# A change to a kernel

A Trainium2 kernel in Tile. Each change is traced through the code before it is run; then its result is given, and at the end why.

## The kernel

This version passes the check below. Parts that the changes do not touch are left out, as marked.

~~~python
from contextlib import ExitStack
import concourse.bass as bass
import concourse.tile as tile
from concourse import mybir
from concourse.bass import ds
from concourse.masks import make_identity, make_upper_triangular
from concourse._compat import with_exitstack
F32 = mybir.dt.float32
BF16 = mybir.dt.bfloat16
I32 = mybir.dt.int32
AF = mybir.ActivationFunctionType
ALU = mybir.AluOpType
AX = mybir.AxisListType
PSUM = bass.MemoryType.PSUM
DRAM = bass.MemoryType.DRAM
P = 128
CW = 512
TPC = CW // P
TR = 256
# ... lines 20 to 22 left out
def kernel_body(ctx: ExitStack, tc: tile.TileContext, out: bass.AP, **a):
    nc = tc.nc
    x, adj, adjT = a["x"], a["adj"], a["adjT"]
    N, D = x.shape
    DB = D // P
    NT = N // P
    NC = N // CW
# ... lines 30 to 34 left out
    E0 = a["L0_ffn_gate_w"].shape[2]
# ... lines 36 to 40 left out
    small = ctx.enter_context(tc.tile_pool(name="small", bufs=3))
# ... lines 42 to 44 left out
    mhalf = const.tile([P, NT // 2], F32, name="mhalf")
    nc.gpsimd.memset(mhalf, -0.5)
    cmax = const.tile([1, NC], F32, name="cmax")
    x1d = [dram.tile([CW, D], F32, name=f"x1d{c}") for c in range(NC)]
    def load(pool, src, name, eng=None):
        t = pool.tile(list(src.shape), F32, name=name)
        (eng or nc.sync).dma_start(t, src)
# ... lines 52 to 56 left out
    def layernorm(src, dst):
        T = src.shape[1]
        st = small.tile([P, T, 6], F32, name="ln_st")
        mv = small.tile([P, T, 2], F32, name="ln_mv")
        rs = small.tile([P, T], F32, name="ln_rs")
        for t in range(T):
            nc.vector.bn_stats(st[:, t, :], src[:, t, :])
            nc.vector.bn_aggr(mv[:, t, :], st[:, t, :])
        nc.vector.tensor_scalar(rs, mv[:, :, 1], EPS, None, ALU.add)
        nc.gpsimd.tensor_tensor(rs, rs, mhalf[:, :T], ALU.pow)
        for t in range(T):
            nc.vector.tensor_scalar(
                dst[:, t, :], src[:, t, :], mv[:, t, 0:1], rs[:, t:t + 1],
                ALU.subtract, ALU.mult,
            )
    def transpose_chunk(psum, tag, src, evac):
        for k in range(DB):
            ps = psum.tile([P, CW], F32, name="ps_tr", tag=tag)
            for t in range(TPC):
                nc.tensor.transpose(ps[:, t * P:(t + 1) * P], src[:, t, k * P:(k + 1) * P], ident)
            evac(k, ps)
    def router(ps, bias_b, E, rev, renorm, oh, wv, pool):
        T = ps.shape[1]
        lg = pool.tile([P, T, E], F32, name=f"rt_lg{T}")
        nc.vector.tensor_tensor(lg, ps, bias_b.unsqueeze(1).to_broadcast([P, T, E]), ALU.add)
        sh = [P, T, E]
        red = pool.tile([P, T, 6], F32, name=f"rt_red{T}")
# ... lines 84 to 90 left out
        p = pool.tile(sh, F32, name=f"rt_p{T}")
# ... lines 92 to 112 left out
    def layer_T(psum, tag, xT, w, func, bias, dst, kb, mb):
        for m in range(mb):
            ps = psum.tile([P, CW], F32, name="ps_lt", tag=tag)
            for k in range(kb):
                nc.tensor.matmul(
                    ps, w[:, k, m * P:(m + 1) * P], xT[:, k, :], start=(k == 0), stop=(k == kb - 1)
                )
            nc.scalar.activation(dst[:, m, :], ps, func, bias=bias[:, m:m + 1])
    def after(later, earlier):
# ... lines 122 to 128 stand in the diff
            self.E, self.pool, self.name, self.T = E, pool, name, batches
            self.t0 = [sum(batches[:b]) for b in range(len(batches))]
            self.K = 2 * N // TR + E - 1
            self.C = self.K * TR // P
# ... lines 133 to 138 stand in the diff
            self.ys = dram.tile([2 * N + self.K * TR, D], F32, name=f"{name}_ys")
            self.count = pool.tile([P, 1, E], F32, name=f"{name}_count")
            self.start()
            self.sent = []
            self.oh = []
            for b, T in enumerate(batches):
                t = pool.tile([P, 2 * T + 1, E], BF16, name=f"{name}_oh{b}")
                nc.gpsimd.memset(t[:, :1, :], 0.0)
                self.oh.append(t)
            self.rev = pool.tile([P, max(batches), E], F32, name=f"{name}_rev")
            nc.vector.tensor_scalar(
                self.rev, iota[:, :E].unsqueeze(1).to_broadcast([P, max(batches), E]),
                -1.0, float(E), ALU.mult, ALU.add,
            )
            self.group = pool.tile([P, NT, 2], BF16, name=f"{name}_group")
            for i in range(2):
                nc.vector.tensor_scalar(
                    self.group[:, :, i], iota[:, :NT], float(i * NT), None, ALU.add
                )
        def start(self):
            nc.gpsimd.memset(self.count, 0.0)
        def choose(self, b, logits, bias_b, renorm, pool):
            T, t0 = self.T[b], self.t0[b]
            hots = self.oh[b][:, 1:, :].rearrange("p (t i) e -> p t i e", i=2)
            router(
# ... lines 164 to 170 stand in the diff
            nc.tensor.matmul(
                ps[:, :G * E], tri, oh[:, 1:, :].rearrange("p g e -> p e g"),
                start=True, stop=True,
            )
            nc.tensor.matmul(
                tot[:, :(G + 1) * E], ones, oh.rearrange("p g e -> p e g"), start=True, stop=True
            )
            flat = pool.tile([P, E * (G + 1)], F32, name=f"pl_at{G}")
            at = flat.rearrange("p (e g) -> p e g", e=E)
            nc.vector.tensor_tensor_scan(
                flat, onesf[:, :1].to_broadcast([P, E * (G + 1)]), tot[:, :(G + 1) * E], 0.0,
# ... lines 182 to 187 left out
            nc.vector.tensor_tensor(at, at, from_.to_broadcast([P, E, G + 1]), ALU.add)
            nc.vector.tensor_copy(self.count, at[:, :, G:].rearrange("p e o -> p o e"))
            one = at[:, :, :G]
            nc.vector.tensor_tensor(
                one, one, ps[:, :G * E].rearrange("p (e g) -> p e g", e=E), ALU.add
            )
            row = pool.tile([P, G], F32, name=f"pl_row{G}")
            rowi = pool.tile([P, G], I32, name=f"pl_rowi{G}")
            loi = pool.tile([P, G], I32, name=f"pl_loi{G}")
            nc.vector.tensor_tensor(
                one, one, oh[:, 1:, :].rearrange("p g e -> p e g"), ALU.mult
            )
            nc.vector.tensor_reduce(row, one.rearrange("p e g -> p g e"), AX.X, ALU.add)
            nc.vector.tensor_copy(rowi, row)
            nc.vector.tensor_scalar(loi, rowi, P - 1, None, ALU.bitwise_and)
# ... lines 203 to 211 stand in the diff
                    row[:, g:g + S].unsqueeze(2).to_broadcast([P, S, P]), ALU.is_equal,
                )
        def tables(self, psum, tp, biases):
            E, K, C, name = self.E, self.K, self.C, self.name
            nt = small.tile([P, E], F32, name="tb_nt", bufs=1)
            nti = small.tile([P, E], I32, name="tb_nti", bufs=1)
            ct = small.tile([P, 1, E], F32, name="tb_ct", bufs=1)
            base = small.tile([P, 1, E], F32, name="tb_base", bufs=1)
            nc.vector.tensor_scalar(nt, self.count[:, 0, :], float(TR - 1), None, ALU.add)
            nc.vector.tensor_copy(nti, nt)
            nc.vector.tensor_scalar(nti, nti, TR.bit_length() - 1, None, ALU.arith_shift_right)
# ... lines 223 to 225 left out
            nc.vector.tensor_scalar(base, base, float(TR // P), None, ALU.mult)
            self.tiles = self.pool.tile([1, 1], I32, name=f"{name}_tiles")
            nc.vector.tensor_copy(self.tiles, ct[0:1, 0, E - 1:E])
            ps = psum.tile([P, CW], F32, name="ps_inv", tag="pl")
            group = self.group.rearrange("p t i -> p (t i)")
            shift = tp.tile([P, 2 * NT], F32, name="tb_shift", bufs=1)
            for b, T in enumerate(self.T):
                g0, G = 2 * self.t0[b], 2 * T
                one = tp.tile([P, G, E], F32, name=f"tb_one{G}")
                nc.vector.tensor_tensor(
                    one, self.oh[b][:, 1:, :], base.to_broadcast([P, G, E]), ALU.mult
                )
                nc.vector.tensor_reduce(shift[:, g0:g0 + G], one, AX.X, ALU.add)
            nc.vector.tensor_tensor(shift, shift, self.hi, ALU.add)
            S = 2 * TPC
            for g0 in range(0, 2 * NT, S):
                eq = tp.tile([P, 2, S, C], BF16, name="tb_eq", bufs=3)
                hot = tp.tile([P, S, C], BF16, name="tb_hot", bufs=3)
                nc.vector.tensor_tensor(
                    hot, iota[:, :C].unsqueeze(1).to_broadcast([P, S, C]),
                    shift[:, g0:g0 + S].unsqueeze(2).to_broadcast([P, S, C]), ALU.is_equal,
                )
                nc.scalar.activation(eq[:, 0], hot, AF.Identity, scale=part1)
                nc.vector.tensor_tensor(
                    eq[:, 1], hot, group[:, g0:g0 + S].unsqueeze(2).to_broadcast([P, S, C]),
                    ALU.mult,
                )
                for g in range(S):
                    nc.tensor.matmul(
                        ps[:, :2 * C], self.lo[:, g0 + g, :], eq[:, :, g, :],
                        start=(g0 + g == 0), stop=(g0 + g == 2 * NT - 1),
# ... lines 257 to 273 left out
            tok = tp.tile([P, C], F32, name="tb_tok", bufs=1)
            nc.vector.tensor_copy(inv, ps[:, :2 * C].rearrange("p (a c) -> p a c", a=2))
            nc.vector.tensor_copy(grp, inv[:, 1, :])
            nc.vector.tensor_scalar(grp, grp, NT - 1, None, ALU.bitwise_and)
# ... lines 278 to 292 stand in the diff
                tok, inv[:, 1, :], float(P), inv[:, 0, :], ALU.mult, ALU.add
            )
            nc.vector.tensor_scalar(tok, tok, -1.0, None, ALU.add)
            nc.vector.tensor_scalar(no, inv[:, 0, :], 0.0, None, ALU.is_equal)
            nc.vector.tensor_scalar(inv[:, 1, :], iota[:, :C], float(P), part1, ALU.mult, ALU.add)
            nc.vector.tensor_scalar(inv[:, 1, :], inv[:, 1, :], float(2 * N), None, ALU.add)
            nc.vector.tensor_tensor(no, no, inv[:, 1, :], ALU.mult)
            nc.vector.tensor_tensor(tok, tok, no, ALU.add)
            nc.vector.tensor_copy(self.dst, tok)
            return out
        def fetch(self, k, xk):
            for j in range(TR // P):
                c = k * (TR // P) + j
                nc.gpsimd.indirect_dma_start(
                    out=xk[:, j, :], out_offset=None, in_=self.xd[:, :],
                    in_offset=bass.IndirectOffsetOnAxis(ap=self.src[:, c:c + 1], axis=0),
                )
        def put(self, k, yk):
            for j in range(TR // P):
                c = k * (TR // P) + j
# ... lines 313 to 317 left out
                for o in self.sent[-3:]:
                    tc.declare_no_dep(s_.ins, o.ins, reason="distinct rows")
                if len(self.sent) > 3:
                    after(s_, self.sent[-4])
                self.sent.append(s_)
        def expert(self, k):
            return nc.values_load(
                self.exps[0:1, k:k + 1], engines=[mybir.EngineType.SP],
                min_val=0, max_val=self.E - 1,
# ... lines 327 to 334 stand in the diff
        def prepare(self, b):
            dp, E = self.dp, self.dp.E
            xn = self.pool.tile([P, TPC, D], F32, name="xn_r")
            layernorm(self.source[:, b * TPC:(b + 1) * TPC, :], xn)
            xT = self.pool.tile([P, DB, CW], F32, name="xnT_r", tag="fm", bufs=self.fm)
            nc.sync.dma_start(tokens(dp.xd, b), xn)
            transpose_chunk(
                self.psum, self.tags[0], xn, lambda k, ps: nc.scalar.copy(xT[:, k, :], ps)
            )
            xT = self.hidden(xT)
            ps_l = self.ps[b] = self.psum.tile([P, CW], F32, name="ps_rt", tag=self.tags[1])
            for t in range(TPC):
                nc.tensor.matmul(
                    ps_l[:, t * E:(t + 1) * E], xT[:, 0, t * P:(t + 1) * P], self.w[:, 0, :],
                    start=True, stop=True,
                )
        def choose(self, b):
# ... lines 352 to 358 stand in the diff
            ps = ps_o.tile([P, 2, D], F32, name="ps_y")
            for j in range(2):
                for m in range(kb_out):
                    nc.tensor.matmul(
# ... lines 363 to 367 left out
            dp.put(k, yk)
        def layer(w, xT, mb, func, bias, name):
            hT = pool.tile([P, mb, TR], F32, name=name)
            for mm in range(mb // 2):
                ps = ps_h.tile([P, 2, TR], F32, name="ps_h")
# ... lines 373 to 381 left out
        def tile_of(k, prev):
            e = dp.expert(k)
            xk = pool.tile([P, 2, D], F32, name="xk", bufs=4)
            dp.fetch(k, xk)
            ws = []
            for n, (src, shape) in enumerate(weights):
                w = pool.tile(shape, F32, name=f"wk{n}", bufs=3)
                nc.sync.dma_start(w, src(e))
                ws.append(w)
            bk = pool.tile([P, D], F32, name="bk", bufs=3)
            nc.sync.dma_start(bk, bias_out[ds(e, 1), :].to_broadcast([P, D]))
            ps = ps_t.tile([P, DB, TR], F32, name="ps_xt")
# ... lines 394 to 398 left out
            hT = pool.tile([P, DB, TR], F32, name="xkT")
            nc.vector.tensor_copy(hT, ps)
            for n, (mb, func, bias) in enumerate(layers):
                hT = layer(ws[n], hT, mb, func, bias[:, :, k:k + 1], f"hk{n}")
                if n == 0 and prev is not None:
                    finish(*prev)
            return k, ws[-1], bk, hT
        def run(first, last):
            prev = None
            for k in range(first, last):
                prev = tile_of(k, prev)
# ... lines 410 to 420 stand in the diff
            yg.append(pool.tile([P, TPC, D], F32, name="yg", bufs=3))
            ld = nc.sync.dma_start(yg[i], tokens(dp.ys, i * NC + c))
            for o in dp.sent[-4:]:
                after(ld, o)
        for t in range(TPC):
            s_ = c * TPC + t
            for i in range(2):
                nc.vector.scalar_tensor_tensor(
                    dst[:, s_, :], yg[i][:, t, :], dp.wv[:, s_, i:i + 1], (src, dst)[i][:, s_, :],
                    ALU.mult, ALU.add,
                )
    r0 = ctx.enter_context(tc.tile_pool(name="route0", bufs=1))
    big = ctx.enter_context(tc.tile_pool(name="big", bufs=1))
    gn = big.tile([P, NT, D], F32, name="gn")
    xl = gn
    onehots = gn[:, :NT // 2, :].bitcast(BF16).rearrange("p a (b c) -> p (a b) c", c=P)
    early = ExitStack()
    ra = early.enter_context(tc.tile_pool(name="route0a", bufs=1, side="right"))
    with ExitStack() as s1:
        wp = s1.enter_context(tc.tile_pool(name="w_gnn0", bufs=1))
        w1p = s1.enter_context(tc.tile_pool(name="work1", bufs=1))
        w2p = s1.enter_context(tc.tile_pool(name="work2", bufs=2))
        adp = s1.enter_context(tc.tile_pool(name="adj0", bufs=3))
        ps_y = s1.enter_context(tc.tile_pool(name="ps_y", bufs=2, space=PSUM, reuse_waits="tile"))
        ps_pt = s1.enter_context(tc.tile_pool(name="ps_pt", bufs=1, space=PSUM, reuse_waits="tile"))
        ps_a = s1.enter_context(tc.tile_pool(name="ps_a", bufs=2, space=PSUM, reuse_waits="tile"))
        ps_m = s1.enter_context(tc.tile_pool(name="ps_m", bufs=1, space=PSUM, reuse_waits="tile"))
        for c in range(NC):
# ... lines 449 to 473 left out
        iota = const.tile([P, P], F32, name="iota")
        nc.vector.tensor_tensor_scan(iota, onesf, onesf, -1.0, ALU.mult, ALU.add)
        part1 = const.tile([P, 1], F32, name="part1")
        nc.vector.tensor_reduce(part1, tri, AX.X, ALU.add)
# ... lines 478 to 484 stand in the diff
        lgs = r0.tile([P, NT, E0], F32, name="lgs")
        carry = wp.tile([P, MB, KC - 1], F32, name="carry")
        state = wp.tile([P, MB, NS], F32, name="state")
        dD = wp.tile([P, MB, P], F32, name="dD")
# ... lines 489 to 497 left out
        H = MB // 2
        GS = NS // 2
        STEPS = H * 2 * GS
# ... lines 501 to 508 left out
        def propagation(c):
            halves = psts[c] = []
            for r0 in range(c * CW, c * CW + CW, HW):
                pt = ps_pt.tile([P, DB, HW], F32, name="pt", tag="pt")
                for j4 in range(NT // 4):
                    at = adp.tile([P, 4, HW], F32, name="at")
                    nc.sync.dma_start(
                        at,
                        adjT[j4 * 4 * P:(j4 + 1) * 4 * P, r0:r0 + HW].rearrange(
# ... lines 518 to 520 left out
                    for jj in range(4):
                        j = 4 * j4 + jj
                        for k in range(DB):
                            nc.tensor.matmul(
                                pt[:, k, :], xl[:, j, k * P:(k + 1) * P], at[:, jj, :],
                                start=(j == 0 and k == 0), stop=(j == NT - 1 and k == DB - 1),
# ... lines 527 to 529 left out
                nc.scalar.copy(pts, pt)
                halves.append(pts)
                yield
        class Front:
# ... lines 534 to 544 left out
            EARLY = {
                10: ["stats 0", "stats 1", "root"], 27: ["soft 0"], 29: ["soft 1"],
                30: ["soft 2"], 31: ["soft 3"],
            }
            def __init__(self, c):
                self.c = c
                self.pts = psts.pop(c)
                self.h = w1p.tile([P, TPC, D], F32, name="h", tag="h")
                self.st = small.tile([P, TPC, 6], F32, name="ln_st")
                self.mv = small.tile([P, TPC, 2], F32, name="ln_mv")
                self.rs = small.tile([P, TPC], F32, name="ln_rs")
                self.nm = small.tile([P, TPC], F32, name="ln_nm")
                self.ps, self.psy = {}, {}
# ... lines 558 to 561 left out
            def psum(self, key, shape=(P, CW)):
# ... lines 563 to 567 left out
            def do_gcn(self, hh):
                ps = self.psum(("gcn", hh), (P, 2, D))
# ... lines 570 to 575 left out
            def do_biased(self, hh):
                hs = self.h[:, 2 * hh:2 * hh + 2, :]
                nc.vector.tensor_tensor(
                    hs, self.ps.pop(("gcn", hh)), gcn_b.unsqueeze(1).to_broadcast([P, 2, D]),
# ... lines 580 to 598 left out
            def do_turn(self, k):
                ps = self.psum(("turn", k))
# ... lines 601 to 604 left out
            def do_turned(self, k):
                if k == 0:
                    self.hT = w1p.tile([P, DB, CW], F32, name="hT", tag="hT")
                nc.scalar.activation(
                    self.hT[:, k, :], self.ps.pop(("turn", k)), AF.Identity,
                    bias=ln_b[:, k:k + 1], scale=ln_g[:, k:k + 1],
                )
            def do_xz(self, m):
                if m == 0:
                    self.xc = w1p.tile([P, MB, KC - 1 + CW], F32, name="xc", tag="tmp")
                    self.us = w2p.tile([P, MB, CW], F32, name="us")
                    nc.scalar.copy(self.xc[:, :, :KC - 1], carry)
                ps = self.psum(("xz", m))
# ... lines 618 to 622 left out
            def do_in(self, m):
                if m < MB:
                    nc.scalar.copy(self.xc[:, m, KC - 1:], self.ps[("xz", m)])
                    if m == MB - 1:
                        nc.scalar.copy(carry, self.xc[:, :, CW:])
                else:
                    if m == MB:
                        self.zs = w1p.tile([P, MB, CW], F32, name="zs")
                    nc.scalar.copy(self.zs[:, m - MB, :], self.ps.pop(("xz", m)))
# ... lines 632 to 637 left out
            def do_silu(self, i):
# ... lines 639 to 641 left out
                for m in range(i * H, i * H + H):
                    nc.scalar.activation(
                        self.us[:, m, :], self.ps.pop(("xz", m)), AF.Silu,
                        bias=conv_b[:, m:m + 1],
                    )
            def do_project(self, half):
                if half == 0:
                    self.psum(("dbc", 0))
# ... lines 650 to 655 left out
            def do_scatter(self):
                self.dbc = w1p.tile([W, CW], F32, name="dbc")
                nc.scalar.copy(self.dbc, self.ps.pop(("dbc", 0))[:W, :])
                self.bcd = dram.tile([2 * NS, CW], F32, name=f"bcd{self.c}")
                nc.sync.dma_start(self.bcd, self.dbc[R:W, :])
            def do_dt(self, m):
# ... lines 662 to 665 left out
                nc.tensor.matmul(
                    self.psum(("dt", m)), w_dt[:, m * P:(m + 1) * P], self.dbc[:R, :],
                    start=True, stop=True,
                )
            def do_abs(self, m):
                ps = self.ps.pop(("dt", m))
# ... lines 672 to 702 left out
            nc.sync.dma_start(yd, fronts[c].us)
            return yd
        class Tail:
            def __init__(self, c, hh, kept=None):
# ... lines 707 to 714 stand in the diff
                        tails[1].fetch()
                    if not tails[0].todo:
                        tails.pop(0)
            def fetch(self):
                self.xr = w2p.tile([P, 2, D], F32, name="xr")
                rows = tokens(x, self.c)[:, 2 * self.hh:2 * self.hh + 2, :]
                nc.sync.dma_start(self.xr, rows)
                if self.kept is None:
                    self.y = fronts[self.c].us[:, :, self.hh * HW:(self.hh + 1) * HW]
                else:
                    self.y = adp.tile([P, 4, HW], F32, name="at")
                    nc.sync.dma_start(self.y, self.kept[:, :, self.hh * HW:(self.hh + 1) * HW])
            def product(self, j):
                if self.xr is None:
# ... lines 729 to 736 left out
                nc.tensor.matmul(self.ps[:, j, :], ident, self.xr[:, j, :], start=False, stop=True)
            def put(self):
                s0 = self.c * TPC + 2 * self.hh
                for j in range(2):
                    nc.scalar.activation(
                        self.xr[:, j, :], self.ps[:, j, :], AF.Identity,
                        accum_out=sums[:, s0 + j:s0 + j + 1],
# ... lines 744 to 749 stand in the diff
                for j in range(2):
                    nc.scalar.activation(
                        self.ps[:, j, :], self.ps[:, j, :], AF.Square,
                        bias=nmean[:, s0 + j:s0 + j + 1], accum_out=ssq[:, s0 + j:s0 + j + 1],
                    )
        class Norm:
            def __init__(self, c):
                self.c = c
            @staticmethod
            def root(s0, n):
                nc.vector.tensor_scalar(
                    dev[:, s0:s0 + n], ssq[:, s0:s0 + n], 1.0 / D, EPS, ALU.mult, ALU.add
                )
                nc.gpsimd.tensor_tensor(
                    dev[:, s0:s0 + n], dev[:, s0:s0 + n], mhalf[:, :n], ALU.pow
                )
            @staticmethod
            def shift(s0, n):
                nc.vector.tensor_tensor(
                    shift0[:, s0:s0 + n], nmean[:, s0:s0 + n], dev[:, s0:s0 + n], ALU.mult
                )
# ... lines 771 to 773 left out
            def normal(self):
# ... lines 775 to 780 left out
                nc.sync.dma_start(tokens(dp.xd, self.c), self.x)
            def turn(self):
                self.ps = []
                for k in range(DB):
# ... lines 785 to 789 left out
                    self.ps.append(ps)
            def logits(self):
                xT = w1p.tile([P, DB, CW], F32, name="xnT0", tag="tmp")
                for k in range(DB):
                    nc.scalar.copy(xT[:, k, :], self.ps[k])
                ps = ps_m.tile([P, TPC, E0], F32, name="ps_lg", tag="m2")
                for t in range(TPC):
                    for k in range(DB):
                        nc.tensor.matmul(
                            ps[:, t, :], xT[:, k, t * P:(t + 1) * P], gate_w[:, k, :],
                            start=(k == 0), stop=(k == DB - 1),
                        )
# ... lines 802 to 814 stand in the diff
                self.xr = []
                for hh in range(2):
                    t = w2p.tile([P, 2, D], F32, name="xr")
                    nc.sync.dma_start(t, tokens(x, NC - 1)[:, 2 * hh:2 * hh + 2, :])
                    self.xr.append(t)
            def first(self, hh):
# ... lines 821 to 825 left out
                for j in range(2):
                    nc.tensor.matmul(
                        self.ps[hh][:, j, :], ident, self.xr[hh][:, j, :],
# ... lines 829 to 839 left out
            def norm(self):
                c = NC - 1
                mv = small.tile([P, TPC, 2], F32, name="ln_mv")
                st = small.tile([P, TPC, 6], F32, name="ln_st")
                xn, xT = [], []
                ps_l = ps_m.tile([P, TPC, E0], F32, name="ps_lg", tag="m2")
                for hh in range(2):
                    t0, s0 = 2 * hh, c * TPC + 2 * hh
                    for j in range(2):
                        nc.vector.bn_stats(st[:, t0 + j, :], self.ps[hh][:, j, :])
                        nc.vector.bn_aggr(mv[:, t0 + j, :], st[:, t0 + j, :])
                    rs = dev[:, s0:s0 + 2]
                    nc.vector.tensor_scalar(rs, mv[:, t0:t0 + 2, 1], EPS, None, ALU.add)
                    nc.gpsimd.tensor_tensor(rs, rs, mhalf[:, :2], ALU.pow)
                    nc.vector.scalar_tensor_tensor(
                        shift0[:, s0:s0 + 2], mv[:, t0:t0 + 2, 0], -1.0, rs, ALU.mult, ALU.mult
                    )
                    xn = adp.tile([P, 4, HW], F32, name="at")
                    for j in range(2):
                        nc.scalar.activation(
                            xn[:, j, :], self.ps[hh][:, j, :], AF.Identity,
                            bias=shift0[:, s0 + j:s0 + j + 1], scale=dev[:, s0 + j:s0 + j + 1],
                        )
                    nc.sync.dma_start(tokens(dp.xd, c)[:, t0:t0 + 2, :], xn[:, :2, :])
# ... lines 864 to 872 left out
                    nc.scalar.copy(xT, ps_t)
                    for j in range(2):
                        for k in range(DB):
                            nc.tensor.matmul(
# ... lines 877 to 885 stand in the diff
            def __init__(self, c, i):
                self.c, self.i = c, i
                self.half, r = divmod(i, 2 * GS)
# ... lines 889 to 895 stand in the diff
                    self.cb = w2p.tile([P, 2, CW], F32, name="cb")
                    for t, r0 in ((self.bb, 2 * self.g), (self.cb, NS + 2 * self.g)):
                        nc.sync.dma_start(t, self.f.bcd[r0:r0 + 2, :].partition_broadcast(P))
                else:
# ... lines 900 to 918 left out
            def product(self):
                nc.scalar.copy(
# ... lines 921 to 924 left out
            def pair(self):
                if self.paired:
# ... lines 927 to 929 left out
            def total(self):
                f, m = self.f, self.m
                if self.g == 0:
                    f.psy[m] = ps_y.tile([P, CW], F32, name="psy", tag="psy")
                    nc.tensor.matmul(
                        f.psy[m], dD[:, m, :], f.us[:, m, :], start=True, stop=False
                    )
                last = 0 if self.paired else 1
                for j in range(last + 1):
                    nc.tensor.matmul(
                        f.psy[m], ident, self.hc[:, j, :],
                        start=False, stop=(self.g == GS - 1 and j == last),
                    )
            def gate(self):
                f, m = self.f, self.m
                if self.g == GS - 1:
                    u = f.us[:, m, :]
                    nc.vector.tensor_tensor(u, f.psy.pop(m), f.zs[:, m, :], ALU.mult)
# ... lines 948 to 950 left out
        }):
            pe, dve = [PE_STEP] * STEPS, [DVE_STEP] * STEPS
            for i, names in [*Front.PLAN.items(), *Front.EARLY.items()]:
                for name in names:
                    pe[i % STEPS] += PE_COST.get(name.split()[0], 0.0)
                    dve[i % STEPS] += DVE_COST.get(name.split()[0], 0.0)
            pieces = [0] * STEPS
            for _ in range(2 * NT + 2):
                i = min(range(STEPS), key=lambda i: pe[i] - PE_RATIO * dve[i])
# ... lines 960 to 966 left out
            advance(NT + 1)
            fr = Front(0)
            fr.do_gcn(0)
            advance(NT + 1)
            fr.do_gcn(1)
            prop, left = propagation(1), 2 * NT + 2 - late
            for i in range(9, STEPS):
                fr.at(i, Front.EARLY)
                fr.at(i)
                k = min(FILL.get(i, 0), left)
# ... lines 977 to 983 stand in the diff
                    cur = Step(0, 0)
                    cur.inputs(None)
                    das = [cur.decay(0), cur.decay(1)]
                steps.append(cur)
                if i == 5 and c > 0:
                    if c < NC - 1:
                        kept[c - 1] = keep_gated(c - 1)
                    else:
                        tails.extend(Tail(c - 1, hh) for hh in range(2))
                if i == 8 and c == NC - 2:
                    tails.extend(Tail(k, hh, kept[k]) for k in range(c) for hh in range(2))
                if i == 8:
                    fr = Front(c + 1) if c + 1 < NC else None
                    prop = propagation(c + 2) if c + 2 < NC else iter(())
                if i == STEPS - 1 and fr is not None:
                    fr.at(i, Front.EARLY)
                nxt = Step(*divmod(n + 1, STEPS)) if n + 1 < NC * STEPS else None
                if nxt is not None:
                    nxt.inputs(cur)
                if n > 0:
                    steps[n - 1].pair()
                old, das = das, []
                for j in range(2):
                    cur.scan(j, old[j])
                    if nxt is not None:
                        das.append(nxt.decay(j))
                if 7 < i < STEPS - 1 and fr is not None:
                    fr.at(i, Front.EARLY)
# ... lines 1012 to 1021 stand in the diff
                    fr.at(i)
                Tail.step(tails)
                if c == NC - 1:
                    for piece in NPIECES.get(i, ()):
                        piece()
                    if i == 24:
                        last = Last()
                    elif i in (29, 30):
                        last.first(i - 29)
# ... lines 1031 to 1046 stand in the diff
    wp = ctx.enter_context(tc.tile_pool(name="w_ffn0", bufs=1, reuse_waits="tile"))
    with ExitStack() as s2:
        with ExitStack() as st:
            tp = st.enter_context(tc.tile_pool(name="tiles0", bufs=2, reuse_waits="tile"))
# ... lines 1051 to 1058 stand in the diff
            for c in range(NC):
                nc.sync.dma_start(x2[:, c * TPC:(c + 1) * TPC, :], tokens(x1d[c], 0))
            b_gcn = load(keep, a["L1_gnn_b_gcn"], "b_gcn")
            b_gcn_b = load_bcast(keep, a["L1_gnn_b_gcn_row"], "b_gcn_b")
            w_proj = load(wp, a["L1_gnn_W_proj"], "w_proj")
            b_proj = load(wp, a["L1_gnn_b_proj"], "b_proj")
            w_gcn = load(wp, a["L1_gnn_W_gcn"], "w_gcn")
            expert_tiles(
                dp,
                [st.enter_context(tc.tile_pool(name=n, bufs=f, space=PSUM, reuse_waits="tile"))
# ... lines 1069 to 1078 left out
        keep1 = ctx.enter_context(tc.tile_pool(name="keep1", bufs=1, reuse_waits="tile"))
        x3 = keep1.tile([P, NT, D], F32, name="x3")
        rw1 = load(keep1, a["L1_ffn_router_w1"], "rw1")
        rb1 = load(keep1, a["L1_ffn_router_b1"], "rb1")
        rw2 = load(keep1, a["L1_ffn_router_w2"].rearrange("p (k e) -> p k e", k=1), "rw2")
        rb2 = load_bcast(keep1, a["L1_ffn_router_b2"], "rb2")
# ... lines 1085 to 1096 stand in the diff
        ps_m = s2.enter_context(tc.tile_pool(name="ps_m1", bufs=4, space=PSUM, reuse_waits="tile"))
        def node_features(c):
            xn = wk.tile([P, TPC, D], F32, name="xn", tag="xn_r")
            layernorm(x2[:, c * TPC:(c + 1) * TPC, :], xn)
            xT = wk.tile([P, DB, CW], F32, name="xnT2", tag="fm", bufs=4)
            transpose_chunk(ps_m, "m", xn, lambda k, ps: nc.scalar.copy(xT[:, k, :], ps))
            h2 = wk.tile([P, DB, CW], F32, name="h2", tag="fm", bufs=4)
            layer_T(ps_m, "m", xT, w_proj, AF.Tanh, b_proj, h2, DB, DB)
            for hh in range(TPC // 2):
# ... lines 1106 to 1113 left out
                t0 = c * TPC + 2 * hh
                nc.scalar.copy(gn[:, t0:t0 + 2, :], ps)
        def propagate1(c, before):
            pf = ps_f.tile([P, DB, CW], F32, name="pf")
            cnt = wk.tile([P, 2, CW], BF16, name="cnt", bufs=1)
            for j2 in range(NT // 2):
# ... lines 1120 to 1135 left out
                for jj in range(2):
                    j = 2 * j2 + jj
                    for k in range(DB):
                        nc.tensor.matmul(
                            pf[:, k, :], gn[:, j, k * P:(k + 1) * P], f[:, jj, :],
                            start=(j == 0), stop=(j == NT - 1),
# ... lines 1142 to 1146 left out
            fT = wk.tile([P, DB, CW], F32, name="fT", tag="fm", bufs=4)
            for k in range(DB):
                nc.scalar.activation(fT[:, k, :], pf[:, k, :], AF.Relu, bias=b_gcn[:, k:k + 1])
            for hh in range(TPC // 2):
# ... lines 1151 to 1157 left out
                t0 = c * TPC + 2 * hh
                nc.vector.tensor_tensor(x3[:, t0:t0 + 2, :], ps, x2[:, t0:t0 + 2, :], ALU.add)
        def features_of(j2):
            if j2 % (TPC // 2) == 0:
                c = j2 // (TPC // 2)
                combine(dp, wk, c, x2, x2)
                node_features(c)
        early = route1(wk, ps_m, ("m", "m", "m"), 4)
        def route_of(c):
            def step(j2):
                if j2 == 2:
                    early.prepare(c)
                elif j2 == 6:
                    early.choose(c)
            return step
        for c in range(NC):
            propagate1(c, route_of(c - 1) if c > 0 else features_of)
    most = small.tile([1, 1], F32, name="most", bufs=1)
    mosti = small.tile([1, 1], I32, name="mosti", bufs=1)
    nc.vector.tensor_reduce(most, cmax, AX.X, ALU.max)
    nc.vector.tensor_copy(mosti, most)
    many = nc.values_load(mosti[0:1, 0:1], min_val=0, max_val=N)
    with ExitStack() as s3:
        gp = s3.enter_context(tc.tile_pool(name="topk", bufs=1))
        ps_t = s3.enter_context(tc.tile_pool(name="ps_t", bufs=2, space=PSUM, reuse_waits="tile"))
        ps_m = s3.enter_context(tc.tile_pool(name="ps_m2", bufs=1, space=PSUM, reuse_waits="tile"))
        with tc.If(many > TOPK):
            with tc.For_i(0, NT, 1) as i:
                f = gp.tile([P, N], F32, name="f_all")
# ... lines 1187 to 1190 left out
                one = gp.tile([P, N], BF16, name="one_all")
                nc.gpsimd.memset(one, 1.0)
                eq = gp.tile([P, N], BF16, name="eq")
                pre = gp.tile([P, N], F32, name="pre")
# ... lines 1195 to 1218 left out
                for j4 in range(NT // 4):
# ... lines 1220 to 1224 left out
                    nc.scalar.copy(fT, ps)
                    for jj in range(4):
                        j = 4 * j4 + jj
                        nc.tensor.matmul(
                            pr, fT[:, jj, :], gn[:, j, :], start=(j == 0), stop=(j == NT - 1)
                        )
                row = gp.tile([P, D], F32, name="row")
                xrow = gp.tile([P, D], F32, name="xrow")
                nc.sync.dma_start(xrow, x2[:, ds(i, 1), :].rearrange("p o d -> p (o d)"))
                nc.vector.tensor_tensor(row, pr, b_gcn_b, ALU.add)
                nc.vector.tensor_scalar(row, row, 0.0, None, ALU.max)
                nc.vector.tensor_tensor(row, row, xrow, ALU.add)
                nc.sync.dma_start(x3[:, ds(i, 1), :].rearrange("p o d -> p (o d)"), row)
            dp1.start()
            again = route1(gp, ps_t, ("ps_ta", "ps_ta", "ps_ta"), 1)
            for c in range(NC - 1):
                again.prepare(c)
                again.choose(c)
    with ExitStack() as s4:
        with ExitStack() as st:
            tp = st.enter_context(tc.tile_pool(name="tiles1", bufs=2, reuse_waits="tile"))
            with ExitStack() as sr:
                rp = sr.enter_context(tc.tile_pool(name="route1", bufs=2, reuse_waits="tile"))
                ps_r = sr.enter_context(tc.tile_pool(name="ps_r1", bufs=2, space=PSUM, reuse_waits="tile"))
                rt = route1(rp, ps_r, ("tr", "rt", "pl"), 1)
                rt.prepare(NC - 1)
                rt.choose(NC - 1)
                b1k, b2k = dp1.tables(ps_r, rp, [eb1, eb2])
            expert_tiles(
                dp1,
                [st.enter_context(tc.tile_pool(name=n, bufs=f, space=PSUM, reuse_waits="tile"))
# ... lines 1256 to 1265 left out
        for c in range(NC):
            combine(dp1, op, c, x3, x3)
            nc.sync.dma_start(tokens(out, c), x3[:, c * TPC:(c + 1) * TPC, :])
def _lay_out(inputs):
# ... lines 1270 to 1273 left out
    def rows(w):
# ... lines 1275 to 1323 left out
~~~

## The check

Each version is built for the chip and then run in the instruction-level simulator with its race detector on. The run must end, and the outputs must be finite and agree with the reference within bounds. A version can fail by a data race, a semaphore race, a deadlock, NaN or inf, wrong values, a read of memory that it has not written, or a refusal by the build. The simulator fills memory that was never written with NaN and refuses most reads of bytes that still belong to an earlier tile. Tile gives a tile its slot at its first write; tiles of one tag take their slots in the order in which the code first writes them, while other ready work may be reordered; a deadlock over slots is found when the kernel is built.

## Change 1, to the kernel above

~~~diff
--- before.py
+++ after.py
@@ -122,7 +122,7 @@
         tc.add_manual_dep(
             later.ins, earlier.ins.name,
             mybir.DependencyInfo(mybir.DependencyClass.Sync, mybir.DependencyReason.DATA),
-            reason="rows written by several transfers",
+            reason="order",
         )
     class Dispatch:
         def __init__(self, pool, E, name, batches):
@@ -133,6 +133,7 @@
             self.wv = pool.tile([P, NT, 2], F32, name=f"{name}_wv")
             self.hi = pool.tile([P, 2 * NT], F32, name=f"{name}_hi")
             self.lo = None
+            self.row = {}
             self.src = pool.tile([P, self.C], I32, name=f"{name}_src")
             self.dst = pool.tile([P, self.C], I32, name=f"{name}_dst")
             self.xd = dram.tile([N, D], F32, name=f"{name}_xd")
@@ -164,7 +165,7 @@
                 logits, bias_b, self.E, self.rev[:, :T, :], renorm, hots,
                 self.wv[:, t0:t0 + T, :], pool,
             )
-        def place(self, b, psum, tag, pool, lo_pool):
+        def place(self, b, psum, tag, pool):
             E, G, g0 = self.E, 2 * self.T[b], 2 * self.t0[b]
             oh = self.oh[b]
             ps, tot = (psum.tile([P, CW], F32, name=f"ps_pl{i}", tag=tag) for i in range(2))
@@ -203,9 +204,9 @@
             nc.vector.tensor_scalar(rowi, rowi, P.bit_length() - 1, None, ALU.arith_shift_right)
             nc.vector.tensor_copy(row, loi)
             nc.vector.tensor_copy(self.hi[:, g0:g0 + G], rowi)
-            if self.lo is None:
-                self.lo = lo_pool.tile([P, 2 * NT, P], BF16, name=f"{self.name}_lo", bufs=1)
-            S = 2 * TPC
+            self.row[b] = row
+        def one_hot(self, b):
+            g0, G, S, row = 2 * self.t0[b], 2 * self.T[b], 2 * TPC, self.row.pop(b)
             for g in range(0, G, S):
                 nc.vector.tensor_tensor(
                     self.lo[:, g0 + g:g0 + g + S, :], iota.unsqueeze(1).to_broadcast([P, S, P]),
@@ -278,15 +279,17 @@
             nc.vector.tensor_copy(tok, grp)
             nc.vector.scalar_tensor_tensor(tok, tok, float(P), inv[:, 0, :], ALU.mult, ALU.add)
             nc.vector.tensor_scalar(tok, tok, -1.0, 0.0, ALU.add, ALU.max)
-            nc.vector.tensor_copy(self.src, tok)
+            found = nc.vector.tensor_copy(self.src, tok)
             out = []
             for n, b in enumerate(biases):
                 bk = self.pool.tile([P, b.shape[2], K], F32, name=f"{name}_b{n}")
                 for m in range(b.shape[2]):
-                    nc.vector.tensor_tensor(
+                    mul = nc.vector.tensor_tensor(
                         tmp, ge[:, :, :E],
                         b[:, :, m].unsqueeze(1).to_broadcast([P, K, E]), ALU.mult,
                     )
+                    if n == 0 and m == 0:
+                        after(mul, found)
                     nc.vector.tensor_reduce(bk[:, m, :], tmp, AX.X, ALU.add)
                 out.append(bk)
             nc.vector.scalar_tensor_tensor(
@@ -327,8 +330,8 @@
                 skip_runtime_bounds_check_because="clamped to the last expert",
             )
     class Route:
-        def __init__(self, dp, psum, tags, pool, lo_pool, fm, source, hidden, w, bias_b):
-            self.dp, self.psum, self.tags, self.pool, self.lo_pool = dp, psum, tags, pool, lo_pool
+        def __init__(self, dp, psum, tags, pool, fm, source, hidden, w, bias_b):
+            self.dp, self.psum, self.tags, self.pool = dp, psum, tags, pool
             self.source, self.hidden, self.w, self.bias_b = source, hidden, w, bias_b
             self.ps = {}
             self.fm = fm
@@ -352,7 +355,8 @@
             dp, E = self.dp, self.dp.E
             logits = self.ps.pop(b)[:, :TPC * E].rearrange("p (t e) -> p t e", e=E)
             dp.choose(b, logits, self.bias_b, True, small)
-            dp.place(b, self.psum, self.tags[2], small, self.lo_pool)
+            dp.place(b, self.psum, self.tags[2], small)
+            dp.one_hot(b)
     def expert_tiles(dp, psum, pool, weights, bias_out, layers, kb_out, spare):
         ps_h, ps_o, ps_t = psum
         def finish(k, w, bk, hT):
@@ -410,11 +414,12 @@
             finish(*prev)
         if not spare:
             return run(0, dp.K)
-        most = 2 * N // TR + dp.E // 2
+        most = 2 * N // TR + dp.E // 2 - 1
         tiles = nc.values_load(dp.tiles[0:1, 0:1], min_val=1, max_val=dp.K)
-        run(0, most)
         with tc.If(tiles > most):
             run(most, dp.K)
+        dp.sent = []
+        run(0, most)
     def combine(dp, pool, c, src, dst):
         yg = []
         for i in range(2):
@@ -478,7 +483,7 @@
         nc.vector.tensor_scalar(part1, part1, -1.0, float(P), ALU.mult, ALU.add)
         gate_w = load(const, a["L0_ffn_gate_w"], "gate_w")
         gate_b = load_bcast(const, a["L0_ffn_gate_b"], "gate_b")
-        dp = Dispatch(r0, E0, "d0", [NT - TPC, TPC])
+        dp = Dispatch(r0, E0, "d0", [NT - 2 * TPC, 2 * TPC])
         sums, nmean, ssq, dev, shift0 = (
             r0.tile([P, NT], F32, name=f"x1_{n}") for n in ("sum", "mean", "ssq", "dev", "shift")
         )
@@ -707,8 +712,11 @@
                 self.c, self.hh, self.kept = c, hh, kept
                 self.xr = None
                 self.todo = [lambda: self.product(0), lambda: self.product(1), self.put]
+            rest = []
             @staticmethod
             def step(tails):
+                while Tail.rest:
+                    Tail.rest.pop()()
                 if tails:
                     tails[0].todo.pop(0)()
                     if len(tails) > 1 and tails[1].xr is None:
@@ -744,6 +752,9 @@
                     )
                 rows = tokens(x1d[self.c], 0)[:, 2 * self.hh:2 * self.hh + 2, :]
                 nc.sync.dma_start(rows, self.xr)
+                Tail.rest.append(self.squares)
+            def squares(self):
+                s0 = self.c * TPC + 2 * self.hh
                 nc.scalar.activation(
                     nmean[:, s0:s0 + 2], sums[:, s0:s0 + 2], AF.Identity, scale=-1.0 / D
                 )
@@ -802,13 +813,13 @@
                 nc.scalar.copy(lgs[:, self.c * TPC:(self.c + 1) * TPC, :], ps)
         NORMS = {1: lambda: Norm.root(0, NT // 2), 2: lambda: Norm.shift(0, NT // 2)}
         B0 = NT // 2
-        NORMS[18] = lambda: Norm.root(B0, NT - TPC - B0)
-        NORMS[19] = lambda: Norm.shift(B0, NT - TPC - B0)
+        NORMS[19] = lambda: Norm.root(B0, NT - TPC - B0)
+        NORMS[20] = lambda: Norm.shift(B0, NT - TPC - B0)
         NPIECES = {}
         for c in range(NC - 1):
             nm = Norm(c)
             for d, piece in ((-2, nm.fetch), (0, nm.normal), (1, nm.turn), (2, nm.logits)):
-                NPIECES.setdefault(7 + 3 * c + d, []).append(piece)
+                NPIECES.setdefault(10 + 3 * c + d, []).append(piece)
         class Last:
             def __init__(self):
                 self.y = fronts[NC - 1].us
@@ -877,9 +888,9 @@
                                 ps_l[:, t0 + j, :], xT[:, k, j * P:(j + 1) * P], gate_w[:, k, :],
                                 start=(k == 0), stop=(k == DB - 1),
                             )
-                    nc.scalar.copy(lgs[:, s0:s0 + 2, :], ps_l[:, t0:t0 + 2, :])
+                    done = nc.scalar.copy(lgs[:, s0:s0 + 2, :], ps_l[:, t0:t0 + 2, :])
                 for hh in range(2):
-                    nc.scalar.copy(self.xr[hh], self.ps[hh])
+                    after(nc.scalar.copy(self.xr[hh], self.ps[hh]), done)
                     rows = tokens(x1d[c], 0)[:, 2 * hh:2 * hh + 2, :]
                     nc.sync.dma_start(rows, self.xr[hh])
         class Step:
@@ -889,7 +900,7 @@
                 self.g, self.mi = divmod(r, 2)
                 self.m = 2 * self.half + self.mi
                 self.f = fronts[c]
-                self.paired = c * STEPS + i < NC * STEPS - 4
+                self.paired = c < NC - 1
             def inputs(self, prev):
                 if self.mi == 0:
                     self.bb = w2p.tile([P, 2, CW], F32, name="bb")
@@ -977,7 +988,7 @@
                 advance(k)
                 left -= k
             advance(left)
-            steps, tails, kept = [], [], {}
+            steps, tails, kept, gated, summed = [], [], {}, [], 0
             for n in range(NC * STEPS):
                 c, i = divmod(n, STEPS)
                 if n == 0:
@@ -1012,10 +1023,13 @@
                 if c == NC - 1 and i in NORMS:
                     NORMS[i]()
                 cur.product()
-                if n > 3:
-                    steps[n - 4].gate()
-                if n > 2:
-                    steps[n - 3].total()
+                for k in gated:
+                    steps[k].gate()
+                gated = []
+                while summed < n - 1 and (summed < n - 2 or not steps[summed].paired):
+                    steps[summed].total()
+                    gated.append(summed)
+                    summed += 1
                 if i < 8:
                     fronts[c].at(STEPS + i)
                 elif fr is not None:
@@ -1031,16 +1045,18 @@
                 advance(pieces[i])
                 cur = nxt
             n = NC * STEPS
-            for k in range(n - 3, n):
-                steps[k].total()
-            for k in range(n - 4, n):
+            while summed < n:
+                steps[summed].total()
+                gated.append(summed)
+                summed += 1
+            for k in gated:
                 steps[k].gate()
             for m in range(H, MB):
                 for hh in range(2):
                     last.add(hh, m)
         dp.lo = onehots
-        dp.choose(0, lgs[:, :NT - TPC, :], gate_b, False, ra)
-        dp.place(0, ps_y, "psy", ra, None)
+        dp.choose(0, lgs[:, :dp.T[0], :], gate_b, False, ra)
+        dp.place(0, ps_y, "psy", ra)
         last.norm()
     keep = ctx.enter_context(tc.tile_pool(name="keep", bufs=1, reuse_waits="tile"))
     x2 = keep.tile([P, NT, D], F32, name="x2")
@@ -1051,8 +1067,10 @@
             with ExitStack() as sr:
                 rp = sr.enter_context(tc.tile_pool(name="routing0", bufs=2, reuse_waits="tile"))
                 ps_r = sr.enter_context(tc.tile_pool(name="ps_r0", bufs=2, space=PSUM, reuse_waits="tile"))
-                dp.choose(1, lgs[:, NT - TPC:, :], gate_b, False, ra)
-                dp.place(1, ps_r, "pl", ra, None)
+                dp.choose(1, lgs[:, dp.T[0]:, :], gate_b, False, ra)
+                dp.place(1, ps_r, "pl", ra)
+                for b in range(2):
+                    dp.one_hot(b)
                 b1 = load(wp, a["L0_ffn_b1"], "b1")
                 (b1k,) = dp.tables(ps_r, rp, [b1])
             early.close()
@@ -1085,12 +1103,13 @@
         eb1 = load(keep1, a["L1_ffn_expert_b1"], "eb1")
         eb2 = load(keep1, a["L1_ffn_expert_b2"], "eb2")
         dp1 = Dispatch(keep1, E1, "d1", [TPC] * NC)
+        dp1.lo = keep1.tile([P, 2 * NT, P], BF16, name="d1_lo")
         def route1(pool, psum, tags, fm):
             def hidden(xT):
                 rh = pool.tile([P, 1, CW], F32, name="rh", bufs=1)
                 layer_T(psum, tags[0], xT, rw1, AF.Relu, rb1, rh, DB, 1)
                 return rh
-            return Route(dp1, psum, tags, pool, keep1, fm, x3, hidden, rw2, rb2)
+            return Route(dp1, psum, tags, pool, fm, x3, hidden, rw2, rb2)
         adp = s2.enter_context(tc.tile_pool(name="adj1", bufs=4, reuse_waits="tile"))
         wk = s2.enter_context(tc.tile_pool(name="work_g1", bufs=2, reuse_waits="tile"))
         ps_f = s2.enter_context(tc.tile_pool(name="ps_f", bufs=2, space=PSUM, reuse_waits="tile"))
~~~

### Trace

1. Hunks in diff order.
- `after`: only the reason string changes.
- `Dispatch`: new dict `self.row`. `place` loses `lo_pool` and stores `row`; the one-hot writes to `self.lo` move to `one_hot(b)`.
- `tables`: names `found` and `mul`, with one manual edge between them.
- `Route`: one argument fewer; `choose` calls `place`, then `one_hot`.
- `expert_tiles`: `most` is one lower, the `If` moves in front of `run(0, most)`, and `dp.sent` is reset between them.
- `dp` batches become `[NT - 2*TPC, 2*TPC]`.
- `Tail`: new list `rest`; the mean/square half of `put` becomes `squares`, run at the next `Tail.step`.
- `NORMS` 18/19 become 19/20; `NPIECES` moves by 3.
- `Last.norm`: the two residual copies follow `done`.
- `Step.paired` is false for the whole last chunk; `total` and `gate` are driven by `summed` and `gated`.
- Layer 0: both `one_hot` calls follow `place(1)`. `dp1.lo` is allocated beside `dp1`.

2. Sizes. The schedule fixes them. `EARLY` reaches 31, so STEPS is 32 (MB=4, GS=8). If NC=8, the tails added at c=6, i=8 number 12 and take 36 steps: i=8..31, then c=7, i=0..11. Chunk 6's two tails take i=12..17, which matches the old `NORMS[18]`. So NC=8, NT=32, TPC=4.

3. Is a square sum read before `squares` is traced? The eighth tail (chunk 3, second half) puts at c=6, i=31. Its `squares` runs in `Tail.step` at c=7, i=0. `NORMS[1]`, covering s 0..15, comes at i=1, afterwards. Chunk 6's last put is at i=17 and its `squares` at i=18, after that iteration's NORMS slot; the root is now at 19. `while Tail.rest` runs even with `tails` empty, so nothing is left over. Closed.

4. Does `squares` lose its PSUM tile? It reads and writes `self.ps`. `rest` is drained before the next tail's `product(0)`. No other tile of that tag is first written in between, since `prop` is `iter(())` from the iteration in which these tails start, so no cycle arises. `self.xr` is not used by `squares`, so its DMA is unaffected.

5. Norm pieces. `normal(c)` is at 10+3c: c=3 at 19 uses shifts made at i=2, and c=4 at 22 uses shifts made at i=20. `logits(6)` is at 30, below 32. At i=29 `turn(6)` is traced before `last.first(0)`; at 30 `logits(6)` before `last.first(1)`. Could Last's PSUM tiles block `logits(6)`? Its `ps_lg` is tag "m2" of a one-buffer pool; `Last.norm` also needs that tag while `self.ps` is live, so Last's tiles cannot be in it. The tags of `turn` are left out; `logits` does not depend on Last, so a tile of Last simply waits for it.

6. `total`/`gate`. In paired chunks the loop at n sums step n-3, as before, and gates it at n+1. In the last chunk it sums step n-2, whose `product` was issued in iteration n-2. At the transition n=226, steps 223 (paired, last of c=6) and 224 (g=0, m=0) are both summed. Step 222 (m=2) is gated first, freeing one of the two `psy` slots for m=0. At 227, gates 223 and 224 precede the sum of 225, so m=3's slot is free for m=1. Mid-chunk, step 240 opens m=2 after gate(238), and 241 opens m=3 after gate(239). At n=255, step 253 is summed; the tail sums 254 and 255, then gates 253, 254, 255. Every step is summed and gated once, in order.

7. Does unpaired lose a term? `last = 0 if self.paired else 1` makes both halves of `hc` go through `ident`, with stop on j==last. `pair` tests the same flag. The start flag is on the `dD` matmul at g=0. Closed.

8. Batches 24 and 8 give G=48 and 16; the tags differ (`pl_row48`, `pl_row16`), so the held row 0 is not displaced in `ra` with bufs=1. The sum of G, and hence the size, is as with 56 and 8. PSUM columns shrink for batch 0. `lgs[:, 24:]` covers chunks 6 and 7, both written by `logits(6)` and `Last.norm`.

9. `dp.lo = onehots` aliases gn's first half. 16·256 fp32 is 8192 bf16 = 64 groups of 128, matching 2·NT. `one_hot(0)` writes groups 0..47 and `one_hot(1)` 48..63, both before `tables` reads `self.lo`. Readers of gn as `xl` are earlier, and `early.close()` comes after the last read of `row`. For layer 1 `dp1.lo` is set before any `choose`, and `row.pop` follows each `place`, including the rerun inside the other `If`.

10. Manual edges. `found` precedes `mul` in program order and reads `tok`, made from `inv`/`grp`; nothing printed before `found` needs `mul`. `done` reads `ps_l`, which needs no residual copy. No cycles. Both pairs share an engine, and the edges are Sync.

11. The `If` first. With E=8, K=39 and `most` is 35, so the `If` covers tiles 35..38 and the rest covers 0..34: each tile once. Destination rows are distinct, and tile order does not alter sums. `run` begins with `prev = None` each time, so no tile is carried across.

12. Is a conditional put unordered with `combine`? `combine` adds edges only to the last four puts of `run(0, most)`. The first put after the reset has no `declare_no_dep` against the conditional puts, so the ordinary write-after-write tracking on `ys` holds it behind the tracked one. Up to three earlier conditional puts had mutual edges removed. Whether history retains them is not printed. However 70 later puts and 70 fetches follow on the GpSimd queue, each DMA lane's wait is on a growing count, and later fetches and puts are waited for. A pass of that wait implies the earlier full increments of the lane, provided the lanes rotate. The Trainium skill warns that two DMAs in flight on one semaphore can mix counts; the issue of ordering here is left to Tile, which generates the waits. This remains a residual race possibility, only when the branch is taken.

13. First writes of pool tiles now fall inside the `If`. If it is skipped, do later tiles still wait for older owners? The topk block already has pools first written inside an `If`, whose space later pools take. That is a similar dependence on the join, not a proof; no printed line shows a missing wait.

14. Weighing: the schedule changes agree with their shifted indices, and no certain fault was found. The riskiest access is `combine`'s read of `ys` after the conditional puts, covered only in part by the tracked dependence that resetting `dp.sent` leaves in force. The forecast is a pass, with a data race as the alternative.

Verdict before the run: it passes the check (chance of passing: 72 in 100).

### Result

The version passed the check. It also gave the right result on a Trainium2 chip.

## Why change 1 passed

A near version read memory that it had not written, or went out of bounds:

~~~text
RuntimeError: Attempt to read data for sbuf tensor x1_ssq_322 (id: 65) accessed memory that's partially uninitialized
~~~

From that version to this one:

~~~diff
--- before.py
+++ after.py
@@ -814,6 +814,6 @@
         NORMS = {1: lambda: Norm.root(0, NT // 2), 2: lambda: Norm.shift(0, NT // 2)}
         B0 = NT // 2
-        NORMS[18] = lambda: Norm.root(B0, NT - TPC - B0)
-        NORMS[19] = lambda: Norm.shift(B0, NT - TPC - B0)
+        NORMS[19] = lambda: Norm.root(B0, NT - TPC - B0)
+        NORMS[20] = lambda: Norm.shift(B0, NT - TPC - B0)
         NPIECES = {}
         for c in range(NC - 1):
~~~

The place where it could most easily have broken is the last chunk's second root over `ssq`, the one that reads chunk 6's columns; the first, at i=1, reads columns 0 to 15. The change moves the `Square` activations out of `put` into `squares`, which `Tail.rest.append(self.squares)` holds back until the next `Tail.step`. In an iteration of the loop, `NORMS[i]()` is traced before `Tail.step(tails)`.

With NC=8 and STEPS=32, as the schedule implies, the tails of chunk 6 take i=12 to 17 of the last chunk. The second `put` comes at 17, so its `squares` comes at 18, after that iteration's NORMS slot. `Norm.root(B0, NT - TPC - B0)` reads columns 16 to 27 of `ssq`, and columns 26 and 27 are written by that last `squares`.

The near version differs only in leaving the two entries at 18 and 19. Its root at 18 therefore reads two columns that nothing has yet written, and the message names `x1_ssq_322` as "partially uninitialized". `NORMS[19]` puts the root one iteration after `squares`. `NORMS[20]` keeps the shift behind the root, and `10 + 3 * c + d` puts `normal` of chunk 4 at 22, after the shift.

The rule is from the code and the message: trace order fixes which write a read can see. Before the change `put` wrote `ssq` itself at 17, so 18 was late enough.

The trace in hindsight. Step 3 decided it: it places chunk 6's last `squares` at i=18 behind that iteration's NORMS slot and the root at 19. The near version's message confirms that order.

Step 2 takes 32 steps from "`EARLY` reaches 31", and step 11 uses "With E=8, K=39": both are inferred, since the values of MB, NS and E are not printed. Step 5 only excludes the tag "m2" for Last's PSUM tiles; the lines that give their tag are left out.

The pass settles for the checker the slot and order doubts on the paths that ran. Step 12's conditional puts and step 13's skipped `If` stay open: no output shows which branch was taken, so the other branch counts as not run.

To carry over. When a change defers a write to the next call of a stepping routine, check in trace order every read scheduled in the following iteration, above all one traced ahead of that call; here the reads had to move one iteration later.
